# Start-up and language-adapter phase reordered per token group, with the parameter columns moved to other PSUM banks

A Trainium2 kernel in raw Bass, reviewed for correctness before it was run.

## The reference

~~~python
import numpy as np
import jax
import jax.numpy as jnp
def _softmax(x, axis=-1):
    return jax.nn.softmax(x, axis=axis)
def _gelu(x):
    return jax.nn.gelu(x, approximate=True)
def _silu(x):
    return jax.nn.silu(x)
def _sigmoid(x):
    return jax.nn.sigmoid(x)
def _layernorm(x, axis=-1, eps=1e-05):
    m = jnp.mean(x, axis=axis, keepdims=True)
    v = jnp.var(x, axis=axis, keepdims=True)
    return (x - m) / jnp.sqrt(v + eps)
def _scatter_add(tgt, idx, src, axis=0):
    return tgt.at[idx].add(src)
def _segment_sum(src, seg, n):
    return jax.ops.segment_sum(src, seg, n)
kernel_name = 'mk_adaln_ffn_d1_seqx_r8_d6c93b'
def setup_inputs(seed: int=0):
    np.random.seed(seed)
    _w = jnp.asarray
    def _rec_inputs():
        import jax
        import jax.numpy as jnp
        _rk = jax.random.key(seed)
        x = -7.109e-05 + 0.9999 * jax.random.normal(jax.random.fold_in(_rk, 1), (8, 128, 128), jnp.float32)
        _lenS = 128 - jax.random.randint(jax.random.fold_in(_rk, 7), (8,), 0, max(1, 128 // 4) + 1, jnp.int32)
        _lenS2 = 128 - jax.random.randint(jax.random.fold_in(_rk, 8), (8,), 0, max(1, 128 // 4) + 1, jnp.int32)
        itok_B_0_8 = jax.random.randint(jax.random.fold_in(_rk, 11), (8,), 0, 9, jnp.int32)
        return (x, itok_B_0_8)
    x, itok_B_0_8 = _rec_inputs()
    def _L0_cond_setup():
        import jax, jax.numpy as jnp
        import numpy as np
        LN_EPS = 1e-05
        key = jax.random.key(seed)
        ks = jax.random.split(key, 8)
        B, S, H, A, L = (32, 256, 128, 32, 10)
        return {'hidden_states': jax.random.normal(ks[0], (B, S, H), dtype=jnp.float32), 'language_ids': jax.random.randint(ks[1], (B,), 0, L, dtype=jnp.int64), 'W1': jax.random.normal(ks[2], (L, H, A), dtype=jnp.float32) * (1.0 / np.sqrt(H)), 'b1': jnp.zeros((L, A), dtype=jnp.float32), 'W2': jax.random.normal(ks[3], (L, A, H), dtype=jnp.float32) * (1.0 / np.sqrt(A)), 'b2': jnp.zeros((L, H), dtype=jnp.float32), 'gamma': jnp.ones((L, H), dtype=jnp.float32), 'beta': jnp.zeros((L, H), dtype=jnp.float32)}
    _L0_cond_all = _L0_cond_setup()
    _L0_cond_in = {k: v for k, v in _L0_cond_all.items() if k in ('W1', 'b1', 'W2', 'b2', 'gamma', 'beta')}
    del _L0_cond_all
    def _L0_ffn_setup():
        import jax, jax.numpy as jnp
        import numpy as np
        S, B, D, FF, E = (128, 2, 128, 256, 8)
        key = jax.random.key(seed)
        ks = jax.random.split(key, 8)
        s = 0.02
        return {'hidden_states': jax.random.normal(ks[0], (S, B, D), dtype=jnp.float32), 'router_w': jax.random.normal(ks[1], (E, D), dtype=jnp.float32) * s, 'expert_gate': jax.random.normal(ks[2], (E, D, FF), dtype=jnp.float32) * s, 'expert_up': jax.random.normal(ks[3], (E, D, FF), dtype=jnp.float32) * s, 'expert_down': jax.random.normal(ks[4], (E, FF, D), dtype=jnp.float32) * s, 'shared_gate': jax.random.normal(ks[5], (D, FF), dtype=jnp.float32) * s, 'shared_up': jax.random.normal(ks[6], (D, FF), dtype=jnp.float32) * s, 'shared_down': jax.random.normal(ks[7], (FF, D), dtype=jnp.float32) * s}
    _L0_ffn_all = _L0_ffn_setup()
    _L0_ffn_in = {k: v for k, v in _L0_ffn_all.items() if k in ('router_w', 'expert_gate', 'expert_up', 'expert_down', 'shared_gate', 'shared_up', 'shared_down')}
    del _L0_ffn_all
    return {'x': x, 'itok_B_0_8': itok_B_0_8, 'L0_cond_W1': _L0_cond_in['W1'], 'L0_cond_b1': _L0_cond_in['b1'], 'L0_cond_W2': _L0_cond_in['W2'], 'L0_cond_b2': _L0_cond_in['b2'], 'L0_cond_gamma': _L0_cond_in['gamma'], 'L0_cond_beta': _L0_cond_in['beta'], 'L0_ffn_router_w': _L0_ffn_in['router_w'], 'L0_ffn_expert_gate': _L0_ffn_in['expert_gate'], 'L0_ffn_expert_up': _L0_ffn_in['expert_up'], 'L0_ffn_expert_down': _L0_ffn_in['expert_down'], 'L0_ffn_shared_gate': _L0_ffn_in['shared_gate'], 'L0_ffn_shared_up': _L0_ffn_in['shared_up'], 'L0_ffn_shared_down': _L0_ffn_in['shared_down']}
def reference(x, itok_B_0_8, L0_cond_W1, L0_cond_b1, L0_cond_W2, L0_cond_b2, L0_cond_gamma, L0_cond_beta, L0_ffn_router_w, L0_ffn_expert_gate, L0_ffn_expert_up, L0_ffn_expert_down, L0_ffn_shared_gate, L0_ffn_shared_up, L0_ffn_shared_down):
    import jax
    import jax.numpy as jnp
    def _L0_cond_ref(hidden_states, language_ids, W1, b1, W2, b2, gamma, beta):
        import jax, jax.numpy as jnp
        import numpy as np
        LN_EPS = 1e-05
        w1 = W1[language_ids]
        w2 = W2[language_ids]
        h = jnp.einsum('bsh,bha->bsa', hidden_states, w1) + b1[language_ids][:, None, :]
        h = jax.nn.relu(h)
        adapted = jnp.einsum('bsa,bah->bsh', h, w2) + b2[language_ids][:, None, :]
        x = hidden_states + adapted
        mean = jnp.mean(x, axis=-1, keepdims=True)
        var = jnp.mean(jnp.square(x - mean), axis=-1, keepdims=True)
        normed = (x - mean) * jax.lax.rsqrt(var + LN_EPS)
        return normed * gamma[language_ids][:, None, :] + beta[language_ids][:, None, :]
    def _L0_ffn_ref(hidden_states, router_w, expert_gate, expert_up, expert_down, shared_gate, shared_up, shared_down):
        import jax, jax.numpy as jnp
        import numpy as np
        S, B, D, FF, E = (128, 2, 128, 256, 8)
        seq, bs, d = hidden_states.shape
        n_experts = expert_gate.shape[0]
        x = hidden_states.reshape(-1, d)
        logits = jnp.einsum('td,ed->te', x, router_w)
        top_logit = jnp.max(logits, axis=-1)
        top_idx = jnp.argmax(logits, axis=-1)
        score = jax.nn.sigmoid(top_logit)
        onehot = jax.nn.one_hot(top_idx, n_experts, dtype=x.dtype)
        xs = x * score[:, None]
        g = jnp.einsum('td,edf->etf', xs, expert_gate)
        u = jnp.einsum('td,edf->etf', xs, expert_up)
        h = jax.nn.silu(g) * u
        eo = jnp.einsum('etf,efd->etd', h, expert_down)
        moe_out = jnp.einsum('te,etd->td', onehot, eo)
        sh = jax.nn.silu(x @ shared_gate) * (x @ shared_up) @ shared_down
        return (moe_out + sh).reshape(seq, bs, d)
    x = x + _L0_ffn_ref(_L0_cond_ref(x, itok_B_0_8, L0_cond_W1, L0_cond_b1, L0_cond_W2, L0_cond_b2, L0_cond_gamma, L0_cond_beta), L0_ffn_router_w, L0_ffn_expert_gate, L0_ffn_expert_up, L0_ffn_expert_down, L0_ffn_shared_gate, L0_ffn_shared_up, L0_ffn_shared_down)
    return x
_drawn_inputs = setup_inputs
def setup_inputs(seed=0):
    import zlib
    import numpy as np
    out = dict(_drawn_inputs(seed))
    spreads = {'L0_cond_b1': (0.0, 0.8),
     'L0_cond_b2': (0.0, 0.8),
     'L0_cond_gamma': (1.0, 0.6),
     'L0_cond_beta': (0.0, 0.8)}
    factors = {'L0_cond_W1': 8.0,
     'L0_cond_W2': 8.0,
     'L0_ffn_router_w': 8.0,
     'L0_ffn_expert_gate': 8.0,
     'L0_ffn_expert_up': 8.0,
     'L0_ffn_expert_down': 8.0,
     'L0_ffn_shared_gate': 6.311,
     'L0_ffn_shared_up': 6.285,
     'L0_ffn_shared_down': 6.283}
    for name, (base, spread) in spreads.items():
        noise = np.random.default_rng([zlib.crc32(name.encode()), seed]).standard_normal(out[name].shape)
        drawn = base * np.exp(spread * noise) if base else spread * noise
        out[name] = jnp.asarray(drawn.astype(out[name].dtype))
    for name, factor in factors.items():
        out[name] = (out[name] * factor).astype(out[name].dtype)
    return out
~~~

## The kernel before

This version passed the check below.

Parts that the change does not touch are left out, as marked.

~~~python
from contextlib import ExitStack
import concourse.bass as bass
from concourse import mybir
from concourse.alu_op_type import AluOpType as ALU
P = 128
F32 = mybir.dt.float32
BF16 = mybir.dt.bfloat16
I32 = mybir.dt.int32
U32 = mybir.dt.uint32
ACT = mybir.ActivationFunctionType
AX_X = mybir.AxisListType.X
LN_EPS = 1e-5
def adaln_moe_kernel(nc, x, ids, w1, b1, w2, b2, gamma, beta, router_w,
                     expert_gate, expert_up, expert_down, shared_gate, shared_up, shared_down, out):
    B, S, H = x.shape
    L, _, A = w1.shape
    E, _, FF = expert_gate.shape
    K2 = FF // P
    T = B * S
    assert S == P and H == P and K2 == 2
    GROUPS = 2
    GB = B // GROUPS
    OVER = (T - P) // P
    TILES = E + OVER
    RARE = 4
    FIRST, KEPT, USED = 0, E, 2 * E
    AGAIN = 2 * E + 1
    ALL = AGAIN + E
    COUNT = ALL + 1
    ROW = H + 1
    SEGMENTS = [(0, 4), (4, B)]
    NO_TOKEN = 4 * T
    slots_x = nc.dram_tensor("slots_x", (TILES * P, ROW), F32, kind="Internal").ap()
    slots_r = nc.dram_tensor("slots_r", (TILES * P, H), F32, kind="Internal").ap()
    out_rows = out.rearrange("b s h -> (b s) h")
    with ExitStack() as ctx:
        def sb(name, shape, dt=F32):
            return ctx.enter_context(nc.sbuf_tensor(name, shape, dt))
        def sem(name):
            return ctx.enter_context(nc.semaphore(name))
        bank = [ctx.enter_context(nc.psum_tensor(f"bank{i}", [P, 512], F32)) for i in range(8)]
# ... lines 42 to 123 left out
        lang_hot_done, params_ps, params_done = sem("lang_hot_done"), sem("params_ps"), sem("params_done")
        w1_even, w1_odd, xT_ps, xT_done = sem("w1_even"), sem("w1_odd"), sem("xT_ps"), sem("xT_done")
        hT_ps, hT_act, hT_dve, v_ps = sem("hT_ps"), sem("hT_act"), sem("hT_dve"), sem("v_ps")
        stats_done, mv_done, std_done, rstd_done = sem("stats_done"), sem("mv_done"), sem("std_done"), sem("rstd_done")
        z_done, zT_ps = sem("z_done"), sem("zT_ps")
        nT_act, nT_dve = sem("nT_act"), sem("nT_dve")
        logits_ps, top_done, tanh_done, score_done = sem("logits_ps"), sem("top_done"), sem("tanh_done"), sem("score_done")
        route = [sem(f"route{g}") for g in range(GROUPS)]
        hot_done, pos_ps, pos_read, table_done = sem("hot_done"), sem("pos_ps"), sem("pos_read"), sem("table_done")
        count_ps, over_n_done, shift_ps, warm_set = sem("count_ps"), sem("over_n_done"), sem("shift_ps"), sem("warm_set")
        slot_done, over_ex_done = sem("slot_done"), sem("over_ex_done")
        n_ps, scaled = sem("n_ps"), sem("scaled")
# ... lines 136 to 138 left out
        PIECES = [(E, E + 1), (E + 1, E + RARE), (0, 3), (3, E), (E + RARE, TILES)]
# ... lines 140 to 160 left out
        EX_X, EX_GU, EX_H, EX_Y = (2, 5), (0, 1), (4, 7), (3, 6)
        BY_ACT, BY_DVE = (0, 1, 2, 3, 4, 5, 6, 7), ()
# ... lines 163 to 165 left out
        Z_LAST = tuple(range(B))
        NUM = (2, 5)
        SH_Y = (3, 6, 4, 5)
        SH_BANKS = [(0, 7), (1, 2)]
        def h_place(b):
            bk = bank[(2, 3, 6, 7)[2 * (b // GB) + b % 2]]
            at = (b % GB) // 2
            return bk[0:A, at * S:(at + 1) * S]
        RELU_ORDER = ((0, 1, 2, 3), (4, 6, 5, 7))
        def relu_done(b):
            return (hT_dve, b // 2 + 1) if b in (1, 3) else (hT_act, (0, 2, 4, 6, 5, 7).index(b) + 1)
        def load_numbers(engine, row, n, high):
            values = []
            for i in range(0, n, 4):
# ... lines 180 to 185 left out
        def _(sp):
            xr = x.rearrange("b s h -> s b h")
            sp.dma_start(x_tok[:, 0:GB, :], xr[:, 0:GB, :]).then_inc(x_in[0], 16)
            sp.dma_start(ids_sb[:], ids.rearrange("(a b) -> a b", a=1).to_broadcast([L, B])).then_inc(ids_in, 16)
            sp.dma_start(x_tok[:, GB:B, :], xr[:, GB:B, :]).then_inc(x_in[1], 16)
            sp.dma_start(b1_rows[:], b1).then_inc(b1_in, 16)
            sp.dma_start(w2_all[0:A, :, :], w2.rearrange("l a h -> a l h")).then_inc(w2_in, 16)
            sp.dma_start(w2_all[A:A + 1, :, :], b2.rearrange("(a l) h -> a l h", a=1)).then_inc(w2_in, 16)
            sp.dma_start(gamma_rows[:], gamma).then_inc(par_in, 16)
            sp.dma_start(beta_rows[:], beta).then_inc(par_in, 16)
            sp.dma_start(rw_rows[:], router_w).then_inc(par_in, 16)
            sp.dma_start(gu_sh[:, 0, :], shared_gate).then_inc(sh_in, 16)
            sp.dma_start(gu_sh[:, 1, :], shared_up).then_inc(sh_in, 16)
            sp.dma_start(down_sh[:], shared_down.rearrange("(k p) h -> p k h", p=P)).then_inc(sh_in, 16)
            sp.wait_ge(dve_const, 3)
            sp.dma_start(slots_x.rearrange("(j p) w -> p j w", p=P),
                         empty_row[:].unsqueeze(1).to_broadcast([P, TILES, ROW])).then_inc(fill_x, 16)
# ... lines 203 to 216 left out
        def _(pool):
            nc.gpsimd.memset(ident[:], 0.0).then_inc(pool_const, 1)
            pool.wait_ge(pool_const, 1)
            nc.gpsimd.affine_select(out=ident[:], in_=ident[:], compare_op=ALU.not_equal, fill=1.0, base=0,
                                    pattern=[[-1, P]], channel_multiplier=1).then_inc(pool_const, 1)
            nc.gpsimd.iota(lang_no[:], [[0, 1]], base=0, channel_multiplier=1,
                           allow_small_or_imprecise_dtypes=True).then_inc(pool_const, 1)
            pool.wait_ge(ids_in, 16)
            lang = load_numbers(nc.gpsimd, ids_sb, B, L - 1)
            pool.wait_ge(w1_in, 16)
            for b in range(0, B, 2):
                nc.gpsimd.tensor_copy(w1_sel[:, b:b + 1, :], w1_all[:, bass.ds(lang[b], 1), :]).then_inc(w1_even, 1)
            nc.gpsimd.memset(tri[:], 1.0).then_inc(pool_const, 1)
            nc.gpsimd.memset(from_first[:, FIRST:E], float(P)).then_inc(pool_const, 1)
            nc.gpsimd.memset(from_first[:, KEPT:KEPT + E], 0.0).then_inc(pool_const, 1)
            nc.gpsimd.memset(from_first[:, USED:USED + 1], float(P)).then_inc(pool_const, 1)
            nc.gpsimd.memset(from_first[:, AGAIN:ALL], -float(P)).then_inc(pool_const, 1)
            nc.gpsimd.memset(from_all[:], float(P)).then_inc(pool_const, 1)
            pool.wait_ge(pool_const, 9)
            nc.gpsimd.affine_select(out=tri[:], in_=tri[:], compare_op=ALU.is_gt, fill=0.0, base=0,
                                    pattern=[[1, P]], channel_multiplier=-1).then_inc(pool_const, 1)
            nc.gpsimd.affine_select(out=from_first[:, FIRST:E], in_=from_first[:, FIRST:E], compare_op=ALU.is_gt,
                                    fill=0.0, base=0, pattern=[[1, E]], channel_multiplier=-1).then_inc(pool_const, 1)
            nc.gpsimd.affine_select(out=from_first[:, KEPT:KEPT + E], in_=from_first[:, KEPT:KEPT + E],
                                    compare_op=ALU.not_equal, fill=float(P), base=0, pattern=[[1, E]],
                                    channel_multiplier=-1).then_inc(pool_const, 1)
            nc.gpsimd.affine_select(out=from_first[:, AGAIN:ALL], in_=from_first[:, AGAIN:ALL], compare_op=ALU.is_gt,
                                    fill=float(P), base=0, pattern=[[1, E]], channel_multiplier=-1).then_inc(pool_const, 1)
            pool.wait_ge(pool_const, 13)
            nc.gpsimd.affine_select(out=from_first[:, AGAIN:ALL], in_=from_first[:, AGAIN:ALL],
                                    compare_op=ALU.not_equal, fill=0.0, base=0, pattern=[[1, E]],
                                    channel_multiplier=-1).then_inc(pool_const, 1)
            nc.gpsimd.affine_select(out=from_all[:], in_=from_all[:], compare_op=ALU.is_gt, fill=0.0, base=0,
                                    pattern=[[1, E + 1]], channel_multiplier=-1).then_inc(pool_const, 1)
            nc.gpsimd.iota(rev[:], [[-1, E]], base=E, channel_multiplier=0,
                           allow_small_or_imprecise_dtypes=True).then_inc(pool_const, 1)
            nc.gpsimd.iota(behind[:], [[-P, E]], base=P * (E - 1), channel_multiplier=0,
                           allow_small_or_imprecise_dtypes=True).then_inc(pool_const, 1)
            nc.gpsimd.iota(thresholds[:], [[P, OVER]], base=P, channel_multiplier=0,
                           allow_small_or_imprecise_dtypes=True).then_inc(pool_const, 1)
            nc.gpsimd.iota(bounds[:], [[P, OVER], [-P, E - 1]], base=P * (E - 2), channel_multiplier=0,
                           allow_small_or_imprecise_dtypes=True).then_inc(pool_const, 1)
            nc.gpsimd.iota(steps[:], [[P, OVER]], base=0, channel_multiplier=0,
                           allow_small_or_imprecise_dtypes=True).then_inc(pool_const, 1)
            nc.gpsimd.iota(x_rows[:, :, H].bitcast(I32), [[P, B]], base=0, channel_multiplier=1).then_inc(pool_const, 1)
            pool.wait_ge(pool_const, 21)
            pool.wait_ge(fill_x, 16)
            for b in range(B):
                pool.wait_ge(slot_done, b // GB + 1)
                pool.wait_ge(scaled, b + 1)
                nc.gpsimd.indirect_dma_start(
                    out=slots_x, out_offset=bass.IndirectOffsetOnAxis(ap=slot[:, b:b + 1], axis=0),
                    in_=x_rows[:, b, :], in_offset=None).then_inc(x_out, 16)
            pool.wait_ge(fill_r, 16)
            for b in range(B):
                pool.wait_ge(r_done, b + 1)
                nc.gpsimd.indirect_dma_start(
                    out=slots_r, out_offset=bass.IndirectOffsetOnAxis(ap=slot[:, b:b + 1], axis=0),
                    in_=r_rows[:, b, :], in_offset=None).then_inc(r_out, 16)
            def tiles_out(run):
                for i, tile in enumerate(run.tiles):
                    pool.wait_ge(slot_x_in[piece_of(tile)], 16)
                    pool.wait_ge(run.y_done, i + 1)
                    nc.gpsimd.indirect_dma_start(
                        out=out_rows,
                        out_offset=bass.IndirectOffsetOnAxis(ap=slot_x[:, tile, H:H + 1].bitcast(U32), axis=0),
                        in_=y[:, tile, :], in_offset=None, bounds_check=T - 1, oob_is_err=False,
                    ).then_inc(run.y_out, 16)
                pool.wait_ge(run.y_out, 16 * run.n)
            with nc.gpsimd.If(rare_in_use(nc.gpsimd)):
                tiles_out(rare)
            tiles_out(main)
            pool.wait_ge(slot_x_in[-1], 16)
            pool.wait_ge(slot_r_in[-1], 16)
        @block.tensor
        def _(pe):
            def keep_warm(n, blocks=4):
                for _ in range(n):
                    nc.tensor.matmul(bank[7][:, 0:blocks * P], warm[:], warm[:].unsqueeze(1).to_broadcast([P, blocks, P]),
                                     start=True, stop=True)
            def turn_z(b):
                pe.wait_ge(z_done, b + 1)
                last = nc.tensor.transpose(z_place(b), z[:, b, :], ident[:])
                if b in Z_LAST:
                    last.then_inc(zT_ps, 1)
            pe.wait_ge(warm_set, 1)
            keep_warm(8)
            pe.wait_ge(pool_const, 2)
            for g in range(GROUPS):
                pe.wait_ge(x_in[g], 16)
                for b in range(g * GB, (g + 1) * GB):
                    last = nc.tensor.transpose(bank[g][:, (b % GB) * S:(b % GB + 1) * S], x_tok[:, b, :], ident[:])
                last.then_inc(xT_ps, 1)
            lang = load_numbers(nc.tensor, ids_sb, B, L - 1)
            pe.wait_ge(b1_in, 16)
            pe.wait_ge(lang_hot_done, 1)
            pe.wait_ge(xT_done, 1)
            nc.tensor.matmul(bank[0][0:A, 2 * B:3 * B], b1_rows[:], lang_hot[:], start=True, stop=True
                             ).then_inc(params_ps, 1)
            for g in range(GROUPS):
                pe.wait_ge(xT_done, g + 1)
                for b in [*range(g * GB, (g + 1) * GB, 2), *range(g * GB + 1, (g + 1) * GB, 2)]:
                    pe.wait_ge(w1_odd if b % 2 else w1_even, b // 2 + 1)
                    last = nc.tensor.matmul(h_place(b), w1_sel[:, b, :], xT[:, b, :], start=True, stop=True)
                    if b % GB >= GB - 2:
                        last.then_inc(hT_ps, 1)
                for b in range(g * GB, (g + 1) * GB):
                    nc.tensor.matmul(bank[4 + g][:, (b % GB) * H:(b % GB + 1) * H], xT[:, b, :], ident[:],
                                     start=(b % GB == 0), stop=False, skip_group_check=True)
                pe.wait_ge(w2_in, 32)
                pe.wait_ge(dve_const, 1)
                for b in RELU_ORDER[g]:
                    pe.wait_ge(*relu_done(b))
                    last = nc.tensor.matmul(bank[4 + g][:, (b % GB) * H:(b % GB + 1) * H], hT[:, b, :],
                                            w2_all[:, bass.ds(lang[b], 1), :], start=False, stop=(b == RELU_ORDER[g][-1]),
                                            skip_group_check=True)
                    if g and b == RELU_ORDER[g][1]:
                        turn_z(0)
                    if g and b == RELU_ORDER[g][2]:
                        turn_z(1)
                last.then_inc(v_ps, 1)
                if g == 0:
                    pe.wait_ge(par_in, 48)
                    pe.wait_ge(xT_done, 2)
                    nc.tensor.matmul(bank[1][:, 0:B], gamma_rows[:], lang_hot[:], start=True, stop=True)
                    nc.tensor.matmul(bank[1][:, B:2 * B], beta_rows[:], lang_hot[:], start=True, stop=True)
                    nc.tensor.transpose(bank[1][:, 3 * B:3 * B + E], rw_rows[:], ident[0:E, 0:E]).then_inc(params_ps, 1)
            def router(first, end):
                for b in range(first, end):
                    if b in BY_DVE:
                        pe.wait_ge(nT_dve, BY_DVE.index(b) + 1)
                    else:
                        pe.wait_ge(nT_act, BY_ACT.index(b) + 1)
                    last = nc.tensor.matmul(bank[NUM[b // GB]][:, (b % GB) * E:(b % GB + 1) * E], nT[:, b, :],
                                            params[:, 3 * B:3 * B + E], start=True, stop=True)
                return last
            def shared_up(i, u, first=0, end=GB):
                (a, b), k = SEGMENTS[i // K2], i % K2
                if i >= 2:
                    pe.wait_ge(hs_done, i - 1)
                last = nc.tensor.matmul(bank[SH_BANKS[k][u]][:, first * S:end * S], gu_sh[:, u, k * P:(k + 1) * P],
                                        nT[:, a + first:a + end, :], start=True, stop=True)
                if end == GB:
                    last.then_inc(su_ps if u else sg_ps, 1)
            def shared_down(b):
                pe.wait_ge(hs_done, K2 * (b // GB + 1))
                pe.wait_ge(scaled, B)
                if b >= len(SH_Y):
                    pe.wait_ge(r_done, b - len(SH_Y) + 1)
                for k in range(K2):
                    last = nc.tensor.matmul(bank[SH_Y[b % len(SH_Y)]][:, 0:H], hs[:, k, b * S:(b + 1) * S],
                                            down_sh[:, k, :], start=(k == 0), stop=(k == K2 - 1))
                last.then_inc(sd_ps, 1)
            def turn_n(g):
                for b in range(g * GB, (g + 1) * GB):
                    last = nc.tensor.transpose(bank[3 + 3 * g][:, (b % GB) * H:(b % GB + 1) * H], nT[:, b, :], ident[:])
                last.then_inc(n_ps, 1)
            def count(g):
                pe.wait_ge(hot_done, g + 1)
                for b in range(g * GB, (g + 1) * GB):
                    last = nc.tensor.matmul(bank[4][0:E, COUNT:COUNT + 1], hot[:, b, :], ones[:, 0:1],
                                            start=False, stop=False, skip_group_check=True)
                last.then_inc(count_ps, 1)
            def places(g):
                at = bank[NUM[g]]
                nc.tensor.matmul(at[:, 0:GB * E], tri[:], hot[:, g * GB:(g + 1) * GB, :], start=True, stop=False,
                                 skip_group_check=True)
                for b in range((g + 1) * GB - 1):
                    after = max(b + 1, g * GB) - g * GB
                    last = nc.tensor.matmul(at[:, after * E:GB * E], ones[:],
                                            hot[:, b:b + 1, :].to_broadcast([P, GB - after, E]),
                                            start=False, stop=(b == (g + 1) * GB - 2), skip_group_check=True)
                last.then_inc(pos_ps, 1)
            turn_z(2)
            pe.wait_ge(params_done, 2)
            turn_z(3)
            keep_warm(1)
            router(0, GB).then_inc(logits_ps, 1)
            turn_n(0)
            pe.wait_ge(sh_in, 48)
            shared_up(0, 0, 0, 2)
            for b in (4, 5):
                turn_z(b)
            pe.wait_ge(pool_const, 21)
            pe.wait_ge(dve_const, 4)
            nc.tensor.matmul(bank[4][:, FIRST:FIRST + E], ones[0:1, :], behind[:], start=True, stop=False,
                             skip_group_check=True)
            count(0)
            places(0)
            pe.wait_ge(over_n_done, 1)
            nc.tensor.matmul(bank[4][:, 0:ALL], over_n[:, 0:1].to_broadcast([E, P]), from_first[:], start=False, stop=False,
                             skip_group_check=True).then_inc(shift_ps, 1)
            turn_z(6)
            shared_up(0, 0, 2, 4)
            pe.wait_ge(nT_act, 5)
            turn_z(7)
            router(4, B).then_inc(logits_ps, 1)
            shared_up(0, 1)
# ... lines 415 to 419 left out
            pe.wait_ge(over_n_done, 2)
            nc.tensor.matmul(bank[4][:, AGAIN:ALL + 1], over_n[:, 1:2].to_broadcast([E, P]), from_all[:], start=False,
                             stop=True, skip_group_check=True).then_inc(shift_ps, 1)
            shared_up(1, 1)
            for i in range(K2, K2 * len(SEGMENTS)):
                shared_up(i, 0)
                shared_up(i, 1)
            for b in range(1):
                shared_down(b)
            rare_used = rare_in_use(nc.tensor)
            expert = load_numbers(nc.tensor, over_ex, OVER, E - 1)
            for b in range(1, B):
                shared_down(b)
            def expert_tiles(run, expert):
                def turn_x(i):
                    pe.wait_ge(slot_x_in[piece_of(run.tiles[i])], 16)
                    if i >= 2:
                        pe.wait_ge(run.exT_done, i - 1)
                    nc.tensor.transpose(bank[EX_X[i % 2]][:, 0:P], slot_x[:, run.tiles[i], 0:H], ident[:]
                                        ).then_inc(run.exT_ps, 1)
                def gate_up(i):
# ... lines 441 to 443 left out
                    if i < run.over:
                        last = nc.tensor.matmul(bank[EX_GU[i % 2]][:], exT[:, i % 2, :],
                                                gu_ex[:, bass.ds(expert[i], 1), :], start=True, stop=True)
                    else:
                        for k in range(2 * K2):
                            last = nc.tensor.matmul(bank[EX_GU[i % 2]][:, k * P:(k + 1) * P],
                                                    gu_ex[:, expert[i], k * P:(k + 1) * P], exT[:, i % 2, :],
                                                    start=True, stop=True)
                    last.then_inc(run.gu_ps, 1)
                def turn_h(i):
                    pe.wait_ge(run.eh_done, i + 1)
                    if i >= 2:
                        pe.wait_ge(run.ehT_done, i - 1)
                    for k in range(K2):
                        last = nc.tensor.transpose(bank[EX_H[i % 2]][:, k * P:(k + 1) * P],
                                                   eh[:, i % 3, k * P:(k + 1) * P], ident[:])
                    last.then_inc(run.ehT_ps, 1)
                def down(i):
                    if i < run.over:
# ... lines 463 to 467 left out
                    for k in range(K2):
                        hidden = ehT[:, i % 2, k, :] if i < run.over else eh[:, i % 3, k * P:(k + 1) * P]
                        last = nc.tensor.matmul(bank[EX_Y[i % 2]][:, 0:H], hidden,
                                                down_ex[:, bass.ds(expert[i], 1), k, :],
                                                start=(k == 0), stop=(k == K2 - 1))
                    last.then_inc(run.y_ps, 1)
                turn_x(0)
                for i in range(run.n + 2):
                    if i + 1 < run.n:
                        turn_x(i + 1)
                    if i - 2 >= run.over:
                        down(i - 2)
                    if i < run.n:
                        gate_up(i)
                    if 0 <= i - 2 < run.over:
                        down(i - 2)
                    if 1 <= i <= run.over:
                        turn_h(i - 1)
            pe.wait_ge(r_done, B)
            pe.wait_ge(gu_in, 32)
            pe.wait_ge(down_in, 16)
            with nc.tensor.If(rare_used):
                expert_tiles(rare, expert[RARE:])
                pe.wait_ge(rare.y_done, rare.n)
            expert_tiles(main, expert[:RARE] + list(range(E)))
        @block.scalar
        def _(act):
            act.dma_start(w1_all[:], w1.rearrange("l h a -> h l a")).then_inc(w1_in, 16)
            act.wait_ge(warm_set, 2)
            nc.scalar.activation(std[:, 0:1], eps[:], ACT.Sqrt)
            for g in range(GROUPS):
                act.wait_ge(xT_ps, g + 1)
                nc.scalar.activation(xT[:, g * GB:(g + 1) * GB, :], bank[g][:], ACT.Copy).then_inc(xT_done, 1)
            act.wait_ge(params_done, 1)
            def relu(b):
                nc.scalar.activation(hT[0:A, b, :], h_place(b), ACT.Relu,
                                     bias=params[0:A, 2 * B + b:2 * B + b + 1]).then_inc(hT_act, 1)
            def deviation(g):
                act.wait_ge(mv_done, (g + 1) * GB)
                nc.scalar.activation(std[:, g * GB:(g + 1) * GB], mv[:, g * GB:(g + 1) * GB, 1], ACT.Sqrt, bias=eps[:]
                                     ).then_inc(std_done, 1)
            def affine(b):
                act.wait_ge(zT_ps, sum(c < b for c in Z_LAST) + 1)
                nc.scalar.activation(nT[:, b, :], z_place(b), ACT.Identity,
                                     scale=params[:, b:b + 1], bias=params[:, B + b:B + b + 1]).then_inc(nT_act, 1)
            def half_tanhs(g):
                act.wait_ge(top_done, g + 1)
                nc.scalar.activation(half_tanh[:, g * GB:(g + 1) * GB], top[:, g * GB:(g + 1) * GB], ACT.Tanh, scale=0.5
                                     ).then_inc(tanh_done, 1)
            def gate_silu(i):
                n = (SEGMENTS[i // K2][1] - SEGMENTS[i // K2][0]) * S
                act.wait_ge(sg_ps, i + 1)
                if i >= 2:
                    act.wait_ge(hs_done, i - 1)
                nc.scalar.activation(sg[:, i % 2, 0:n], bank[SH_BANKS[i % K2][0]][:, 0:n], ACT.Silu).then_inc(sg_done, 1)
            def scale_rows(b):
                act.wait_ge(n_ps, b // GB + 1)
                act.wait_ge(score_done, b // GB + 1)
                nc.scalar.activation(x_rows[:, b, 0:H], bank[3 + 3 * (b // GB)][:, (b % GB) * H:(b % GB + 1) * H],
                                     ACT.Copy, scale=score[:, b:b + 1]).then_inc(scaled, 1)
            act.wait_ge(hT_ps, 1)
            relu(0)
            relu(2)
            act.wait_ge(hT_ps, 3)
            relu(4)
            deviation(0)
            relu(6)
            act.wait_ge(hT_ps, 4)
            relu(5)
            relu(7)
            act.wait_ge(params_done, 2)
            affine(0)
            affine(1)
            affine(2)
            affine(3)
            deviation(1)
            act.wait_ge(std_done, GROUPS)
            nc.scalar.activation(half_tanh[:, B - 1:B], eps[:], ACT.Silu)
            half_tanhs(0)
            affine(4)
            affine(5)
            scale_rows(0)
            affine(6)
            scale_rows(1)
            affine(7)
            scale_rows(2)
            scale_rows(3)
# ... lines 555 to 560 left out
            def expert_tiles(run):
                def x_evacuate(i):
                    act.wait_ge(run.exT_ps, i + 1)
                    if i >= 2:
                        act.wait_ge(run.gu_ps, i - 1)
                    nc.scalar.activation(exT[:, i % 2, :], bank[EX_X[i % 2]][:, 0:P], ACT.Copy).then_inc(run.exT_done, 1)
                def h_evacuate(i):
                    act.wait_ge(run.ehT_ps, i + 1)
                    if i >= 2:
                        act.wait_ge(run.y_ps, i - 1)
                    nc.scalar.activation(ehT[:, i % 2, :, :], bank[EX_H[i % 2]][:, 0:FF], ACT.Copy).then_inc(run.ehT_done, 1)
                x_evacuate(0)
                for i in range(run.n + 1):
                    if i + 1 < run.n:
                        x_evacuate(i + 1)
                    if i < run.n:
                        act.wait_ge(run.gu_ps, i + 1)
                        if i >= 2:
                            act.wait_ge(run.eh_done, i - 1)
                        nc.scalar.activation(eg[:, i % 2, :], bank[EX_GU[i % 2]][:, 0:FF], ACT.Silu
                                             ).then_inc(run.eg_done, 1)
                    if 1 <= i <= run.over:
                        h_evacuate(i - 1)
            with nc.scalar.If(rare_in_use(nc.scalar)):
                expert_tiles(rare)
                act.wait_ge(rare.eh_done, rare.n)
            expert_tiles(main)
        @block.vector
        def _(dve):
            nc.vector.memset(warm[:], 0.0).then_inc(warm_set, 1)
            nc.vector.memset(eps[:], LN_EPS).then_inc(warm_set, 1)
            nc.vector.memset(hT[A:A + 1, :, :], 1.0).then_inc(dve_const, 1)
            nc.vector.memset(empty_row[:], 0.0).then_inc(dve_const, 1)
            dve.wait_ge(dve_const, 2)
            nc.vector.memset(empty_row[:, H:ROW].bitcast(I32), NO_TOKEN).then_inc(dve_const, 1)
            nc.vector.memset(ones[:], 1.0).then_inc(dve_const, 1)
            dve.wait_ge(ids_in, 16)
            dve.wait_ge(pool_const, 3)
            nc.vector.tensor_scalar(lang_hot[:], ids_sb[:], lang_no[0:L, :], None, ALU.is_equal).then_inc(lang_hot_done, 1)
            lang = load_numbers(nc.vector, ids_sb, B, L - 1)
            dve.wait_ge(w1_in, 16)
            for b in range(1, B, 2):
                nc.vector.tensor_copy(w1_sel[:, b:b + 1, :], w1_all[:, bass.ds(lang[b], 1), :]).then_inc(w1_odd, 1)
            dve.wait_ge(params_ps, 1)
            nc.vector.tensor_copy(params[0:A, 2 * B:3 * B], bank[0][0:A, 2 * B:3 * B]).then_inc(params_done, 1)
            dve.wait_ge(params_done, 1)
            def statistics(g):
                dve.wait_ge(v_ps, g + 1)
                for b in range(g * GB, (g + 1) * GB):
                    nc.vector.bn_stats(stats[:, b, :], bank[4 + g][:, (b % GB) * H:(b % GB + 1) * H]
                                       ).then_inc(stats_done, 1)
                for b in range(g * GB, (g + 1) * GB):
                    dve.wait_ge(stats_done, b + 1)
                    nc.vector.bn_aggr(mv[:, b, :], stats[:, b, :]).then_inc(mv_done, 1)
            def deviation(g):
                dve.wait_ge(std_done, g + 1)
                nc.vector.reciprocal(rstd[:, g * GB:(g + 1) * GB], std[:, g * GB:(g + 1) * GB]).then_inc(rstd_done, 1)
            def normalize(b):
                dve.wait_ge(rstd_done, b // GB + 1)
                nc.vector.tensor_scalar(z[:, b, :], bank[4 + b // GB][:, (b % GB) * H:(b % GB + 1) * H],
                                        mv[:, b, 0:1], rstd[:, b:b + 1], ALU.subtract, ALU.mult).then_inc(z_done, 1)
            def affine(b):
                dve.wait_ge(zT_ps, sum(c < b for c in Z_LAST) + 1)
                nc.vector.tensor_scalar(nT[:, b, :], z_place(b), params[:, b:b + 1], params[:, B + b:B + b + 1],
                                        ALU.mult, ALU.add).then_inc(nT_dve, 1)
            for b in range(1, GB, 2):
                dve.wait_ge(hT_ps, 2)
                nc.vector.tensor_scalar(hT[0:A, b, :], h_place(b), params[0:A, 2 * B + b:2 * B + b + 1], 0.0,
                                        ALU.add, ALU.max).then_inc(hT_dve, 1)
            statistics(0)
            dve.wait_ge(params_ps, 2)
            nc.vector.tensor_copy(params[:, 0:2 * B], bank[1][:, 0:2 * B])
            nc.vector.tensor_copy(params[:, 3 * B:3 * B + E], bank[1][:, 3 * B:3 * B + E]).then_inc(params_done, 1)
            deviation(0)
            for b in range(GB):
                normalize(b)
            statistics(1)
            def shared_hidden(i):
                (a, b), k = SEGMENTS[i // K2], i % K2
                dve.wait_ge(sg_done, i + 1)
                dve.wait_ge(su_ps, i + 1)
                nc.vector.tensor_tensor(hs[:, k, a * S:b * S], sg[:, i % 2, 0:(b - a) * S],
                                        bank[SH_BANKS[k][1]][:, 0:(b - a) * S], ALU.mult).then_inc(hs_done, 1)
            def residual(b):
                dve.wait_ge(sd_ps, b + 1)
                nc.vector.tensor_tensor(r_rows[:, b, :], bank[SH_Y[b % len(SH_Y)]][:, 0:H], x_tok[:, b, :], ALU.add
                                        ).then_inc(r_done, 1)
            def of(g, t):
                return t[:, g * GB:(g + 1) * GB]
            def numbers(g):
                return bank[NUM[g]][:, 0:GB * E].rearrange("p (b e) -> p b e", b=GB)
            def find_top(g):
                dve.wait_ge(logits_ps, g + 1)
                nc.vector.tensor_reduce(of(g, top), numbers(g), AX_X, ALU.max).then_inc(top_done, 1)
# ... lines 655 to 662 left out
            def find_first(g):
                dve.wait_ge(route[g], 2)
                nc.vector.tensor_reduce(of(g, first), of(g, ranked), AX_X, ALU.max).then_inc(route[g], 1)
            def find_hot(g):
                dve.wait_ge(route[g], 3)
                nc.vector.tensor_tensor(of(g, hot), of(g, ranked), of(g, first).unsqueeze(2).to_broadcast([P, GB, E]),
                                        ALU.is_equal).then_inc(hot_done, 1)
            def find_base(g):
                nc.vector.tensor_scalar(of(g, base), of(g, first), -float(P), float(P * E), ALU.mult, ALU.add
                                        ).then_inc(route[g], 1)
            def find_score(g):
# ... lines 674 to 705 left out
            def find_slot(g, step, near):
                dve.wait_ge(route[g], step)
                nc.vector.tensor_tensor(of(g, slot), near, of(g, shifted), ALU.add).then_inc(slot_done, 1)
            dve.wait_ge(pool_const, 21)
            find_top(0)
            find_is_top(0)
            deviation(1)
            find_ranked(0)
            normalize(4)
# ... lines 715 to 820 left out
_INS = ["x", "itok_B_0_8", "L0_cond_W1", "L0_cond_b1", "L0_cond_W2", "L0_cond_b2", "L0_cond_gamma", "L0_cond_beta",
        "L0_ffn_router_w", "L0_ffn_expert_gate", "L0_ffn_expert_up", "L0_ffn_expert_down",
        "L0_ffn_shared_gate", "L0_ffn_shared_up", "L0_ffn_shared_down"]
def kernel(**inputs):
# ... lines 825 to 830 left out
    for name in _INS:
        a = _np.ascontiguousarray(inputs[name])
        arrays[f"in_{name}_dram"] = a
        args.append(nc.dram_tensor(f"in_{name}_dram", a.shape, _mybir.dt.from_np(a.dtype), kind="ExternalInput").ap())
    out = nc.dram_tensor("out_dram", inputs["x"].shape, _mybir.dt.float32, kind="ExternalOutput").ap()
# ... lines 836 to 839 left out
~~~

## The change

The change lets the first half of the batch run through the adapter before the second half of x has arrived. The tensor engine turns only group 0, seeds its residual sum straight from `x_tok` with the identity as stationary operand, and runs group 0's down and up projections. Only then does it turn group 1, and the scalar engine evacuates xT in the same order. The b1 columns move to bank 6 and the gamma, beta and router columns to bank 0. `params` then holds them contiguously, and one copy replaces two.

~~~diff
--- before.py
+++ after.py
@@ -298,50 +298,59 @@
                 pe.wait_ge(z_done, b + 1)
                 last = nc.tensor.transpose(z_place(b), z[:, b, :], ident[:])
                 if b in Z_LAST:
                     last.then_inc(zT_ps, 1)
-            pe.wait_ge(warm_set, 1)
-            keep_warm(8)
-            pe.wait_ge(pool_const, 2)
-            for g in range(GROUPS):
+            def turn_tokens(g):
                 pe.wait_ge(x_in[g], 16)
                 for b in range(g * GB, (g + 1) * GB):
                     last = nc.tensor.transpose(bank[g][:, (b % GB) * S:(b % GB + 1) * S], x_tok[:, b, :], ident[:])
                 last.then_inc(xT_ps, 1)
-            lang = load_numbers(nc.tensor, ids_sb, B, L - 1)
-            pe.wait_ge(b1_in, 16)
-            pe.wait_ge(lang_hot_done, 1)
-            pe.wait_ge(xT_done, 1)
-            nc.tensor.matmul(bank[0][0:A, 2 * B:3 * B], b1_rows[:], lang_hot[:], start=True, stop=True
-                             ).then_inc(params_ps, 1)
-            for g in range(GROUPS):
+            def start_v(first, end):
+                nc.tensor.matmul(bank[4 + first // GB][:, (first % GB) * H:(first % GB + end - first) * H], ident[:],
+                                 x_tok[:, first:end, :], start=(first % GB == 0), stop=False, skip_group_check=True)
+            def adapter_down(g):
                 pe.wait_ge(xT_done, g + 1)
                 for b in [*range(g * GB, (g + 1) * GB, 2), *range(g * GB + 1, (g + 1) * GB, 2)]:
                     pe.wait_ge(w1_odd if b % 2 else w1_even, b // 2 + 1)
                     last = nc.tensor.matmul(h_place(b), w1_sel[:, b, :], xT[:, b, :], start=True, stop=True)
                     if b % GB >= GB - 2:
                         last.then_inc(hT_ps, 1)
-                for b in range(g * GB, (g + 1) * GB):
-                    nc.tensor.matmul(bank[4 + g][:, (b % GB) * H:(b % GB + 1) * H], xT[:, b, :], ident[:],
-                                     start=(b % GB == 0), stop=False, skip_group_check=True)
-                pe.wait_ge(w2_in, 32)
-                pe.wait_ge(dve_const, 1)
-                for b in RELU_ORDER[g]:
-                    pe.wait_ge(*relu_done(b))
-                    last = nc.tensor.matmul(bank[4 + g][:, (b % GB) * H:(b % GB + 1) * H], hT[:, b, :],
-                                            w2_all[:, bass.ds(lang[b], 1), :], start=False, stop=(b == RELU_ORDER[g][-1]),
-                                            skip_group_check=True)
-                    if g and b == RELU_ORDER[g][1]:
-                        turn_z(0)
-                    if g and b == RELU_ORDER[g][2]:
-                        turn_z(1)
-                last.then_inc(v_ps, 1)
-                if g == 0:
-                    pe.wait_ge(par_in, 48)
-                    pe.wait_ge(xT_done, 2)
-                    nc.tensor.matmul(bank[1][:, 0:B], gamma_rows[:], lang_hot[:], start=True, stop=True)
-                    nc.tensor.matmul(bank[1][:, B:2 * B], beta_rows[:], lang_hot[:], start=True, stop=True)
-                    nc.tensor.transpose(bank[1][:, 3 * B:3 * B + E], rw_rows[:], ident[0:E, 0:E]).then_inc(params_ps, 1)
+            def adapter_up(b):
+                pe.wait_ge(*relu_done(b))
+                last = nc.tensor.matmul(bank[4 + b // GB][:, (b % GB) * H:(b % GB + 1) * H], hT[:, b, :],
+                                        w2_all[:, bass.ds(lang[b], 1), :], start=False,
+                                        stop=(b == RELU_ORDER[b // GB][-1]), skip_group_check=True)
+                if b == RELU_ORDER[b // GB][-1]:
+                    last.then_inc(v_ps, 1)
+            pe.wait_ge(warm_set, 1)
+            keep_warm(8)
+            pe.wait_ge(pool_const, 2)
+            turn_tokens(0)
+            start_v(0, 2)
+            lang = load_numbers(nc.tensor, ids_sb, B, L - 1)
+            pe.wait_ge(b1_in, 16)
+            pe.wait_ge(lang_hot_done, 1)
+            nc.tensor.matmul(bank[6][0:A, 0:B], b1_rows[:], lang_hot[:], start=True, stop=True).then_inc(params_ps, 1)
+            adapter_down(0)
+            start_v(2, GB)
+            pe.wait_ge(w2_in, 32)
+            pe.wait_ge(dve_const, 1)
+            for b in RELU_ORDER[0]:
+                adapter_up(b)
+            pe.wait_ge(par_in, 48)
+            nc.tensor.matmul(bank[0][:, 0:B], gamma_rows[:], lang_hot[:], start=True, stop=True)
+            nc.tensor.matmul(bank[0][:, B:2 * B], beta_rows[:], lang_hot[:], start=True, stop=True)
+            nc.tensor.transpose(bank[0][:, 2 * B:2 * B + E], rw_rows[:], ident[0:E, 0:E]).then_inc(params_ps, 1)
+            turn_tokens(1)
+            start_v(GB, B)
+            adapter_down(1)
+            for b in RELU_ORDER[1][:2]:
+                adapter_up(b)
+            pe.wait_ge(params_done, 2)
+            turn_z(0)
+            adapter_up(RELU_ORDER[1][2])
+            turn_z(1)
+            adapter_up(RELU_ORDER[1][3])
             def router(first, end):
                 for b in range(first, end):
                     if b in BY_DVE:
                         pe.wait_ge(nT_dve, BY_DVE.index(b) + 1)
@@ -387,9 +396,8 @@
                                             hot[:, b:b + 1, :].to_broadcast([P, GB - after, E]),
                                             start=False, stop=(b == (g + 1) * GB - 2), skip_group_check=True)
                 last.then_inc(pos_ps, 1)
             turn_z(2)
-            pe.wait_ge(params_done, 2)
             turn_z(3)
             keep_warm(1)
             router(0, GB).then_inc(logits_ps, 1)
             turn_n(0)
@@ -494,23 +502,22 @@
         def _(act):
             act.dma_start(w1_all[:], w1.rearrange("l h a -> h l a")).then_inc(w1_in, 16)
             act.wait_ge(warm_set, 2)
             nc.scalar.activation(std[:, 0:1], eps[:], ACT.Sqrt)
-            for g in range(GROUPS):
+            def xT_evacuate(g):
                 act.wait_ge(xT_ps, g + 1)
                 nc.scalar.activation(xT[:, g * GB:(g + 1) * GB, :], bank[g][:], ACT.Copy).then_inc(xT_done, 1)
-            act.wait_ge(params_done, 1)
             def relu(b):
                 nc.scalar.activation(hT[0:A, b, :], h_place(b), ACT.Relu,
-                                     bias=params[0:A, 2 * B + b:2 * B + b + 1]).then_inc(hT_act, 1)
+                                     bias=params[0:A, b:b + 1]).then_inc(hT_act, 1)
             def deviation(g):
                 act.wait_ge(mv_done, (g + 1) * GB)
                 nc.scalar.activation(std[:, g * GB:(g + 1) * GB], mv[:, g * GB:(g + 1) * GB, 1], ACT.Sqrt, bias=eps[:]
                                      ).then_inc(std_done, 1)
             def affine(b):
                 act.wait_ge(zT_ps, sum(c < b for c in Z_LAST) + 1)
                 nc.scalar.activation(nT[:, b, :], z_place(b), ACT.Identity,
-                                     scale=params[:, b:b + 1], bias=params[:, B + b:B + b + 1]).then_inc(nT_act, 1)
+                                     scale=params[:, B + b:B + b + 1], bias=params[:, 2 * B + b:2 * B + b + 1]).then_inc(nT_act, 1)
             def half_tanhs(g):
                 act.wait_ge(top_done, g + 1)
                 nc.scalar.activation(half_tanh[:, g * GB:(g + 1) * GB], top[:, g * GB:(g + 1) * GB], ACT.Tanh, scale=0.5
                                      ).then_inc(tanh_done, 1)
@@ -524,14 +531,17 @@
                 act.wait_ge(n_ps, b // GB + 1)
                 act.wait_ge(score_done, b // GB + 1)
                 nc.scalar.activation(x_rows[:, b, 0:H], bank[3 + 3 * (b // GB)][:, (b % GB) * H:(b % GB + 1) * H],
                                      ACT.Copy, scale=score[:, b:b + 1]).then_inc(scaled, 1)
+            xT_evacuate(0)
+            act.wait_ge(params_done, 1)
             act.wait_ge(hT_ps, 1)
             relu(0)
             relu(2)
+            xT_evacuate(1)
+            deviation(0)
             act.wait_ge(hT_ps, 3)
             relu(4)
-            deviation(0)
             relu(6)
             act.wait_ge(hT_ps, 4)
             relu(5)
             relu(7)
@@ -601,9 +611,9 @@
             dve.wait_ge(w1_in, 16)
             for b in range(1, B, 2):
                 nc.vector.tensor_copy(w1_sel[:, b:b + 1, :], w1_all[:, bass.ds(lang[b], 1), :]).then_inc(w1_odd, 1)
             dve.wait_ge(params_ps, 1)
-            nc.vector.tensor_copy(params[0:A, 2 * B:3 * B], bank[0][0:A, 2 * B:3 * B]).then_inc(params_done, 1)
+            nc.vector.tensor_copy(params[0:A, 0:B], bank[6][0:A, 0:B]).then_inc(params_done, 1)
             dve.wait_ge(params_done, 1)
             def statistics(g):
                 dve.wait_ge(v_ps, g + 1)
                 for b in range(g * GB, (g + 1) * GB):
@@ -624,14 +634,13 @@
                 nc.vector.tensor_scalar(nT[:, b, :], z_place(b), params[:, b:b + 1], params[:, B + b:B + b + 1],
                                         ALU.mult, ALU.add).then_inc(nT_dve, 1)
             for b in range(1, GB, 2):
                 dve.wait_ge(hT_ps, 2)
-                nc.vector.tensor_scalar(hT[0:A, b, :], h_place(b), params[0:A, 2 * B + b:2 * B + b + 1], 0.0,
+                nc.vector.tensor_scalar(hT[0:A, b, :], h_place(b), params[0:A, b:b + 1], 0.0,
                                         ALU.add, ALU.max).then_inc(hT_dve, 1)
             statistics(0)
             dve.wait_ge(params_ps, 2)
-            nc.vector.tensor_copy(params[:, 0:2 * B], bank[1][:, 0:2 * B])
-            nc.vector.tensor_copy(params[:, 3 * B:3 * B + E], bank[1][:, 3 * B:3 * B + E]).then_inc(params_done, 1)
+            nc.vector.tensor_copy(params[:, B:3 * B + E], bank[0][:, 0:2 * B + E]).then_inc(params_done, 1)
             deviation(0)
             for b in range(GB):
                 normalize(b)
             statistics(1)
~~~

## The check

The check is the build for the chip, then a run in the instruction-level simulator with its race detector on. The run must end, and the outputs must be finite and agree with the reference within bounds. The ways it can end:

A. it passes
B. a data race: two accesses to the same memory (SBUF, PSUM or DRAM) that nothing orders, a PSUM bank conflict among them
C. a semaphore race: a wait that different increments can meet, or an increment or clear that is not ordered with a wait and can change what the wait sees
D. deadlock or hang: instructions wait on each other for ever, whether the build finds the cycle, the simulator stops, or the run times out
E. NaN or inf turns up in an output or on the way
F. wrong values: finite, but they differ from the reference by more than the check allows
G. a read of memory that was never written or still holds another tile's data, or an access out of bounds
H. the build refuses the kernel: no space, an operand or instruction that the hardware rules do not allow, or a check of the builder such as low-precision accumulation
I. the chip stops the program with an error

## The review, before the run

**Bank 0.** `turn_tokens(0)` writes it and `xT_evacuate(0)` reads it. The gamma, beta and router columns overwrite it after `adapter_down(0)` has waited for `xT_done` 1. DVE reads columns 0:24 after `params_ps` 2. PE waits for `params_done` 2 before `turn_z(0)`, the first to reuse the bank, and so also before `shared_up(0, 0, 0, 2)`. Safe.

**Bank 6.** b1 goes to `bank[6][0:A, 0:B]` and DVE copies it after `params_ps` 1. `h_place(4)` overwrites it in `adapter_down(1)`. That follows `adapter_up(0)`, which waits for `hT_act` 1. ACT's `relu(0)` follows `act.wait_ge(params_done, 1)`, so the copy is finished. Safe.

**Bank 1.** Only `turn_tokens(1)` writes it in this phase. `adapter_down(1)` waits for `xT_done` 2. Safe.

**Banks 4 and 5.** `start_v(0, 2)` covers columns 0:256 with start=True and clears the whole bank's written-bits. `start_v(2, GB)` covers 256:512 with start=False, so it overwrites. `start_v(GB, B)` covers 0:512 of bank 5 with start=True. `adapter_up` then accumulates, and `v_ps` rises once per group, at b=3 and b=7. I @ x equals the former xT.T @ I. Safe.

**`params`.** b1 is at 0:8, gamma 8:16, beta 16:24, router 24:32. The copy moves 24 columns into 24. ACT's `affine` uses `B + b` and `2 * B + b`, and `router` still reads `3 * B:3 * B + E`. DVE's `affine` keeps the old columns, but `BY_DVE` is empty. DVE's second copy does not touch 0:8, which ACT may still be reading.

**Counts.** `hT_ps` rises at b=2, 3, 6, 7, and the waits for 1, 2, 3, 4 match. `hT_act` runs in order 0, 2, 4, 6, 5, 7, as `relu_done` expects. `xT_ps` and `xT_done` reach 2, `params_ps` 2, `params_done` 2.

**Deadlock.** ACT's `xT_evacuate(1)` needs `turn_tokens(1)`, which needs ACT's relu 0 and 2 and DVE's relu 1 and 3, all issued earlier. ACT's `deviation(0)` needs `v_ps` 1 from group 0 only. `turn_z(0)` and `turn_z(1)` need DVE's normalisations, which precede `statistics(1)`. No cycle.

**`ids_sb` on the tensor engine, the least trusted place.** `lang = load_numbers(nc.tensor, ids_sb, B, L - 1)` reads `ids_sb`, filled by an SP DMA that signals `ids_in`. Pool and DVE wait for `ids_in` 16 before their loads. PE has no such wait in the code shown.

SP issues x group 0, then ids, then x group 1. Formerly PE had waited for both `x_in[0]` and `x_in[1]` before the load. The Trainium skill's page "DMA: Bandwidth & Descriptors" says a semaphore increment lands only after every earlier write from the same SDMA engine. It also says a 128-partition transfer uses all 16 engines. The group 1 transfer is such a transfer and was issued behind ids, so its full count covered the ids write.

Now only `turn_tokens(0)` precedes the load, so PE has waited for `warm_set`, `pool_const` 2 and `x_in[0]`. The `x_in[0]` DMA was issued before ids and says nothing about it. `pool_const` 2 is reached before Pool waits for `ids_in`. The wait for `lang_hot_done`, which would carry the order through DVE, comes two lines after the load. The write and the read are therefore unordered.

In time, four transposes and a 256-column matmul stand between the wait and the load. The tiny ids transfer will probably have landed, so values are likely right and the detector is what would object. A pass remains possible if the left-out body of `load_numbers` waits, or if the detector does not follow register loads. Pool's explicit wait argues against the first.

**Numerics and build.** All fp32; the 3-D moving operand is the form `shared_up` already uses; at most 512 columns per matmul.

Chances: A 0.37, B 0.51, C 0.01, D 0.02, E 0.01, F 0.02, G 0.04, H 0.01, I 0.01.

Forecast: B

## The result

The version failed with a data race.

~~~text
RaceCondition: Single-core race (core 0)
READ(ids_sb) without proper synchronization with prior op WRITE(ids_sb) that updates ids_in to 16, but this READ only waited on ids_in >= 0. The prior op is SDMA packets on HWDGE queue of SP (qSPDynamicHW) engines 0,1,2,3,4,5,6,7,8,9 (#1 on engine 0).
Prior Instruction I-53 :  SP DMACopy out=[dt.int32@ids_sb_set:[[8, 10], [1, 8]]] in=[dt.int32@in_itok_B_0_8_dram_set:[[0, 10], [1, 8]]] queue=qSPDynamicHW mode=Copy oob_is_err=True cce_op=AluOpType.bypass single_packet=False ant_dge_precooked=True  update:S[ids_in]+=16
Current Instruction I-348 :  PE TensorLoad out=[R[PE_ids_sb_0], R[PE_ids_sb_1], R[PE_ids_sb_2], R[PE_ids_sb_3]] in=[dt.int32@ids_sb_set:[[8, 1], [1, 4]]] 
~~~

## The repair

A later version passed the same check. Against the failing version:

~~~diff
--- before.py
+++ after.py
@@ -320,18 +320,19 @@
                                         w2_all[:, bass.ds(lang[b], 1), :], start=False,
                                         stop=(b == RELU_ORDER[b // GB][-1]), skip_group_check=True)
                 if b == RELU_ORDER[b // GB][-1]:
                     last.then_inc(v_ps, 1)
             pe.wait_ge(warm_set, 1)
             keep_warm(8)
             pe.wait_ge(pool_const, 2)
             turn_tokens(0)
             start_v(0, 2)
+            pe.wait_ge(ids_in, 16)
             lang = load_numbers(nc.tensor, ids_sb, B, L - 1)
             pe.wait_ge(b1_in, 16)
             pe.wait_ge(lang_hot_done, 1)
             nc.tensor.matmul(bank[6][0:A, 0:B], b1_rows[:], lang_hot[:], start=True, stop=True).then_inc(params_ps, 1)
             adapter_down(0)
             start_v(2, GB)
             pe.wait_ge(w2_in, 32)
             pe.wait_ge(dve_const, 1)
             for b in RELU_ORDER[0]:
~~~

## Why

**The fault.** SP fills `ids_sb` with a DMA that ends in `.then_inc(ids_in, 16)`. PE reads it with `lang = load_numbers(nc.tensor, ids_sb, B, L - 1)`. After the change, the PE waits before that line are `pe.wait_ge(warm_set, 1)`, `pe.wait_ge(pool_const, 2)` and, inside `turn_tokens(0)`, `pe.wait_ge(x_in[g], 16)` with g=0. None of them implies that the ids have landed:

- `warm_set` comes from a DVE memset at the head of the DVE stream.
- `pool_const` reaches 2 before Pool's own `pool.wait_ge(ids_in, 16)`.
- `x_in[0]` belongs to the DMA that SP issues just before the ids DMA.

The wait on `lang_hot_done` would carry the order, since DVE waits for `ids_in` before it computes `lang_hot`. It stands two lines after the load.

**The message.** The write is the SP copy that "updates ids_in to 16", spread over engines 0 to 9. The ten rows of the `[L, B]` destination explain the ten engines. The read is a PE `TensorLoad` of four ids into `PE_ids_sb_0` to `PE_ids_sb_3`, the first step of the loop over four numbers at a time. The detector found that PE "only waited on ids_in >= 0", so it had no wait on that semaphore at all. This also shows that the left-out body of `load_numbers` contains no such wait before its load.

**Why the earlier version passed.** Its PE loop waited for both `x_in[0]` and `x_in[1]` before the same load, also with no `ids_in` wait. SP issues the group 1 transfer after the ids DMA, on the same queue. That transfer has 128 partitions outermost and so uses all 16 engines, engines 0 to 9 among them. Each engine's semaphore write lands only after that engine's earlier writes, as the Trainium skill's page "DMA: Bandwidth & Descriptors" states. A full `x_in[1]` therefore covered the ids write.

That the detector credits this path is inferred from the earlier pass, because no other ordering wait stands before the load there. Moving `turn_tokens(1)` behind the group 0 adapter work took away that cover, and nothing in the diff replaced it.

**The repair.** One line, `pe.wait_ge(ids_in, 16)`, is placed directly before the load. One DMA increments `ids_in`, by 16, so the wait is met only when all its data has landed. This is a cure: the write now orders before the read on the semaphore that belongs to it, whatever the order of the x transfers. It adds no cycle, because the ids DMA is the second instruction of the printed SP stream and waits for nothing from PE. The later version passed the same check with no other change, so the bank moves, the new `params` columns and the reordered ACT stream have no part in the fault.

**Not settled.** The report does not show whether any stale id was read, or whether the output values would have been right. Moving the load below `pe.wait_ge(lang_hot_done, 1)` should also order the two through DVE (not run).

## On a chip

It could do harm on a chip: nothing orders the ids DMA before the PE register load, so a late ids transfer would leave old bytes in the registers and `w2_all[:, bass.ds(lang[b], 1), :]` could select wrong weights. This rests on the code and on the rule that an intermediate completion count does not tell which bytes of a DMA have landed, while here PE waits for no count of the ids DMA at all; no run shows how often the load would come too early.

## The review in hindsight

The review found the fault and chose the right letter. The deciding step was to list what PE had waited for before `load_numbers` and compare it with the issue order on SP: "The `x_in[0]` DMA was issued before ids and says nothing about it." It also explained why the earlier version was safe, through the group 1 transfer on all 16 engines, so the reordering could be named as the cause.

One side remark is weaker than it reads. "four transposes and a 256-column matmul stand between the wait and the load" treats PE array work as delay before a register load. The skill's pages say that a sequencer hands engine instructions to a queue and can go on reading others meanwhile. Whether this load waits for those matmuls is not shown. The forecast did not depend on it.

The 0.37 left for a pass was put down to the unseen body of `load_numbers` and to whether the detector follows register loads. The explicit `ids_in` wait directly in front of the same call on Pool was good evidence against a wait inside, and the review said so. DVE's wait shows less, because the `lang_hot` line between it and the call reads `ids_sb` and needs it anyway.

## What to carry to other kernels

When a change moves or delays a wait, list every later read on that engine that relied on it, including reads of unrelated buffers. A wait on a later DMA of the same queue can cover an earlier one by accident, when it runs on every DMA engine the earlier one used, and the cover vanishes once the later transfer is awaited elsewhere. Give each consuming engine a wait for the full count on the semaphore of the DMA that fills the buffer, or a wait that carries that order through another engine, before the first read, and count register loads from SBUF as reads.
